# A change to a kernel

A Trainium2 kernel in raw Bass. Each change is traced through the code before it is run; then its result is given, and at the end why.

## The inputs

From the reference program:

~~~python
kernel_name = 'mk_cond_resid_d4_seqx_r8_c07b4d'
~~~

The reference program's inputs, by name, type and shape:

~~~text
x: float32 [32, 32, 256]
itok_B_1_198: int32 [32]
itok_B_0_6: int32 [32]
itok_Bx257_0_4111: int32 [32, 257]
itok_B_37_3939: int32 [32]
itok_B_0_15: int32 [32]
L0_cond_weights: float32 [200, 32, 32]
L1_cond_W: float32 [256, 256]
L1_cond_A: float32 [8, 16, 256]
L1_cond_Bm: float32 [8, 256, 16]
L1_cond_scalings: float32 [8]
L2_cond_Wq: float32 [256, 256]
L2_cond_Wk: float32 [128, 256]
L2_cond_Wv: float32 [128, 256]
L2_cond_Wo: float32 [256, 256]
L2_cond_q_norm_scale: float32 [32]
L2_cond_k_norm_scale: float32 [32]
L2_cond_k_blocks: float32 [4112, 4, 16, 32]
L2_cond_v_blocks: float32 [4112, 4, 16, 32]
L3_cond_W: float32 [16, 256, 256]
L3_cond_b: float32 [16, 256]
~~~

## The kernel

This version passes the check below. Parts that the changes do not touch are left out, as marked.

~~~python
from contextlib import ExitStack
import numpy as np
import concourse.bass as bass
from concourse import mybir
from concourse.alu_op_type import AluOpType as ALU
ACT = mybir.ActivationFunctionType
AX = mybir.AxisListType
F32 = mybir.dt.float32
BF16 = mybir.dt.bfloat16
I32 = mybir.dt.int32
P = 128
B, T, D = 32, 32, 256
KC = D // P
B4 = P // T
NT = B // B4
H, G, HD = 8, 4, 32
GS = H // G
KV = G * HD
BLOCK, WINDOW, NBLK = 16, 128, 257
SLOTS = 257
NPOOL = 16 * NBLK
SCALE = float(D) ** -0.5
EPS = 1e-6
THETA = 10000.0
ADAPTERS, RANK = 8, 16
EXPERTS = 16
NCOND = 200
KEYS = 160
KB = KEYS - P
WB = 11
WROWS = WB * BLOCK
SEQ_U = 11
UNITS = [(0, 11), (11, 11), (22, 10)]
NW = 3
NWI = B * NW
NEW0 = 0
WIN0 = NEW0 + B * T
NROWS = WIN0 + B * WROWS
BIG = 1e30
TURN, PV, TAIL = 6, 7, 12
AHEAD = 8
TWO_PI_HI = 6.28125
TWO_PI_MID = 0.0019350051879882812
TWO_PI_LO = 2 * np.pi - TWO_PI_HI - TWO_PI_MID
ROUND = 12582912.0
PI_SAFE = 3.1415925
EARLY = ("unit_seq", "unit_blk", "unit_row", "wr_seq", "wr_blk", "wr_row", "in_tile", "quad", "inv")
LATE = ("ident",)
# ... lines 49 to 55 left out
        parts = {
            "ident": np.eye(P),
            "iota": r(np.arange(KEYS)),
            "inv": r(inv.astype(np.float32)),
            "quad": c([[q // T == j for j in range(B4)] for q in p]),
            "in_tile": c(p % T),
# ... lines 62 to 74 left out
        parts = {**{k: parts[k] for k in EARLY}, **{k: v for k, v in parts.items() if k not in EARLY}}
# ... lines 76 to 84 left out
def program(nc, x, cond, adapter_idx, table, kv_lens, expert_ids, W0, W1, A1, B1, s1, Wq, Wk, Wv, Wo, q_norm, k_norm,
# ... lines 86 to 88 left out
    def sb(name, shape, dt=F32):
        return ctx.enter_context(nc.sbuf_tensor(name, shape, dt))
    def sem(name):
        return ctx.enter_context(nc.semaphore(name))
    with ctx:
        mix_rows = nc.dram_tensor("mix_rows", [B * T, T], F32).ap()
        kv_rows = nc.dram_tensor("kv_rows", [NROWS, 2 * KV], F32).ap()
        cst = sb("cst", [P, cols.width])
        def C(name, parts=P, a=0, b=None):
            lo, hi = cols.at[name]
            return cst[0:parts, lo + a:(hi if b is None else lo + b)]
        ident = C("ident")
        ones = sb("ones", [P, P])
        nat = sb("nat", [P, 2, 4, D])
# ... lines 103 to 105 left out
        WkvT = sb("WkvT", [P, KC, 2 * KV])
        WqT = sb("WqT", [P, KC, GS, KV])
        WoT = sb("WoT", [P, GS, D])
        AT = sb("AT", [P, KC, P])
        BT = sb("BT", [P, D])
        xin = sb("xin", [P, NT, D])
        mixw = sb("mixw", [P, NT, T])
        kvn = sb("kvn", [P, NT, 2 * KV])
        mixg = kvn[0:B, 0:4, :].rearrange("p n c -> p (n c)")
        mix = sb("mix", [P, NT, P])
        x1T = sb("x1T", [P, KC, B * T])
        qn = x1T[:, :, :].rearrange("p c r -> p (c r)").rearrange("p (n c) -> p n c", n=NT)
        x2T = sb("x2T", [P, KC, B * T])
        xaT = sb("xaT", [P, B * T])
        ksq = sb("ksq", [P, NT, KV])
        ksn = sb("ksn", [P, NT, KV])
        ssq = sb("ssq", [P, NT, H])
        rstd = sb("rstd", [P, NT, H])
        ssk = sb("ssk", [P, NT, G])
        rstdk = sb("rstdk", [P, NT, G])
        eps = sb("eps", [P, 1])
        blk = sb("blk", [P, 3, BLOCK * KV])
        qsq, qcs, qsn = (blk[:, i, :].rearrange("p (n c) -> p n c", n=NT) for i in range(3))
        blkp = sb("blkp", [P, 2, BLOCK * KV])
        lens_i = sb("lens_i", [P, B + 1], I32)
# ... lines 131 to 142 left out
        tab_i = sb("tab_i", [P, 4], I32)
# ... lines 144 to 151 left out
        rowA = sb("rowA", [P, B], I32)
# ... lines 153 to 161 left out
        hi = sb("hi", [P, B])
        sel8 = sb("sel8", [P, NT, B4])
        mask = sb("mask", [P, B, KEYS], BF16)
        NA = 16
        kvA = sb("kvA", [P, NA, 2 * KV])
        kvB_own = sb("kvB", [P, NT // 2, 2 * KV])
        VBD = xin[:, 0:4, :].rearrange("p n c -> p (n c)").rearrange("p (g b c) -> p g b c", g=2, b=B4)
        kvB = lambda g, c: kvB_own[:, g, c] if g < NT // 2 else xin[:, g, c]
        KT = sb("KT", [P, 2, B4, KEYS])
        QBD = sb("QBD", [P, 2, B4, G, GS * T])
        S = sb("S", [P, 2, 2, KEYS])
# ... lines 173 to 177 left out
        PTA = sb("PTA", [P, 3, 2, P])
        PTB = sb("PTB", [P, 2, 2, P])
        oT = sb("oT", [P, 2, B4, GS, T])
        x3T = sb("x3T", [P, 2, KC, P])
        NE = 4
# ... lines 183 to 185 left out
        bank = [ctx.enter_context(nc.psum_tensor(f"bank{i}", [P, 512], F32)) for i in range(8)]
        s_cst0 = sem("cst_early_loaded")
        s_cst, s_lens, s_cond, s_adp, s_ids, s_x = (sem(f"{n}_loaded") for n in ("cst", "lens", "cond", "adp", "ids", "x"))
        s_scal, s_norms, s_wo_l = sem("scal_loaded"), sem("norms_loaded"), sem("wo_loaded")
        s_w1, s_ab, s_kvw, s_qw = sem("w1_loaded"), sem("ab_loaded"), sem("kvw_loaded"), sem("qw_loaded")
        s_set = sem("constants_set")
        s_ix = sem("index_step")
        s_tidx, s_tab = sem("table_index_ready"), sem("table_read")
        s_mixg, s_mixs, s_mixw = sem("mix_gathered"), sem("mix_in_scratch"), sem("mix_loaded")
        s_kn, s_ksin, s_qn, s_qsin, s_pb = (sem(n) for n in ("k_scaled", "k_sines_ready", "q_scaled", "q_sines_ready", "tail_probs_ready"))
        s_bl = [sem(f"blocks_loaded{i}") for i in range(3)]
        s_perm = sem("blocks_permuted")
        s_winw = [sem(f"window_written{i}") for i in range(2)]
        s_neww = sem("new_rows_written")
        s_diag, s_brd, s_inr, s_cnt, s_val, s_nrow, s_rowf, s_rowT, s_rowi = (
            sem(n) for n in ("diagonals_ready", "blocks_broadcast", "writers_ready", "overwrites_counted", "valid_ready",
                             "new_row_found", "key_rows_ready", "key_rows_turned", "key_rows_int"))
        s_wt, s_wtA, s_wtD = sem("weights_turned"), sem("weights_kept_act"), sem("weights_kept_dve")
        s_mix = sem("mix_ready")
        s_l0, s_x1A, s_x1D = sem("mix_done"), sem("x1_kept_act"), sem("x1_kept_dve")
        s_xa, s_xas, s_l1, s_x2 = sem("down_done"), sem("down_kept"), sem("layer1_done"), sem("x2_kept")
        s_am = sem("adapter_mask_ready")
        s_kvp, s_kvk, s_qp, s_qk = sem("kv_projected"), sem("kv_kept"), sem("q_projected"), sem("q_kept")
        s_an, s_tr, s_rt = sem("angles_ready"), sem("trig_ready"), sem("rotation_ready")
        s_sqr, s_ss, s_rt2, s_nstep, s_rot2, s_kready, s_qready = (
            sem(n) for n in ("squares_ready", "sums_ready", "roots_ready", "norm_step", "rotated_half", "k_ready", "q_ready"))
        s_hi, s_dist, s_mask = sem("middles_ready"), sem("distances_ready"), sem("masks_ready")
        dist = lambda g: pr[:, g % 2, g // 2 % 2, :, :]
        s_kvA = [sem(f"kvA_loaded{i}") for i in range(NA)]
        s_kvB = [sem(f"kvB_loaded{i}") for i in range(NT)]
        s_kt, s_kta, s_ktb, s_qt = sem("k_turned"), sem("kA_kept"), sem("kB_kept"), sem("q_kept_diagonal")
        s_qz, s_vbd = sem("q_diagonal_zeroed"), sem("v_diagonal_ready")
        s_sc, s_mx, s_nb, s_exp, s_ri, s_pn = (sem(n) for n in (
            "scores_ready", "max_ready", "bias_ready", "exp_ready", "inverse_ready", "probs_ready"))
        s_pt, s_pts, s_pv, s_ot = sem("probs_turned"), sem("probs_kept"), sem("pv_done"), sem("o_kept")
# ... lines 221 to 225 left out
        q_heads = lambda h: qn[:, 4 * h:4 * h + 4, :].rearrange("p n (h e) -> p n h e", e=HD)
        of_half = lambda t, h: t[:, 4 * h:4 * h + 4, :].rearrange("p n (h e) -> p n h e", e=HD)
        k_sq, k_sin = (lambda h: of_half(ksq, h)), (lambda h: of_half(ksn, h))
        q_sq, q_cos, q_sin = (lambda h: of_half(qsq, h)), (lambda h: of_half(qcs, h)), (lambda h: of_half(qsn, h))
        table_of = lambda j, k, h, nh: rot[:, j, k, 4 * h:4 * h + 4, :].unsqueeze(2).broadcast_to([P, 4, nh, HD])
        turned = lambda m: m // B4 * (B4 + 1) + m % B4 + 2
        block = ctx.enter_context(nc.Block())
        pool_k = k_blocks.rearrange("n g o d -> n (g o d)")
        pool_v = v_blocks.rearrange("n g o d -> n (g o d)")
        LOADS = [(u, kv) for u in range(3) for kv in range(2)]
        out_rows = out.rearrange("b t d -> (b t) d").rearrange("(n p) d -> n p d", p=P)
        @block.sync
        def _(sp):
            sp.dma_start(cond_i[:, :], cond.unsqueeze(1)).then_inc(s_cond, 16)
            sp.dma_start(lens_i[:, 0:B], kv_lens.partition_broadcast(P)).then_inc(s_lens, 16)
            sp.dma_start(cst[:, 0:cols.early], consts[:, 0:cols.early]).then_inc(s_cst0, 16)
            sp.dma_start(nat[:, :, 0, :], W1.rearrange("(c p) d -> p c d", p=P)).then_inc(s_w1, 16)
            for j in range(2):
                sp.dma_start(xin[:, 4 * j:4 * j + 4, :],
                             x.rearrange("b c t -> (b c) t").rearrange("(n p) t -> p n t", p=P)[:, 4 * j:4 * j + 4, :]) \
                    .then_inc(s_x, 16)
            sp.wait_ge(s_mixg, 16)
            sp.dma_start(mix_rows.rearrange("(b c) d -> b (c d)", c=T), mixg).then_inc(s_mixs, 16)
            sp.wait_ge(s_mixs, 16)
            sp.dma_start(mixw[:, :, :], mix_rows.rearrange("(n p) d -> p n d", p=P)).then_inc(s_mixw, 16)
            sp.dma_start(nat[:, 0, 2, :], Wk).then_inc(s_kvw, 16)
            sp.dma_start(nat[:, 1, 2, :], Wv).then_inc(s_kvw, 16)
            sp.dma_start(nat[:, :, 1, :], Wq.rearrange("(c p) d -> p c d", p=P)).then_inc(s_qw, 16)
            for i, (u, kv) in enumerate(LOADS):
                b0, nb_ = UNITS[u]
                n = nb_ * WB
                sp.wait_ge(s_perm, i + 1)
                r0 = WIN0 + b0 * WROWS
                dst = kv_rows[r0:r0 + n * BLOCK, kv * KV:(kv + 1) * KV].rearrange("(p o) c -> p o c", o=BLOCK)
                sp.dma_start(dst, blkp[0:n, i % 2, :].rearrange("p (o c) -> p o c", o=BLOCK)).then_inc(s_winw[i % 2], 16)
            for h in range(2):
                sp.wait_ge(s_kready, h + 1)
                r0 = NEW0 + 4 * h * P
                sp.dma_start(kv_rows[r0:r0 + 4 * P, :].rearrange("(j p) c -> p j c", p=P),
                             kvn[:, 4 * h:4 * h + 4, :]).then_inc(s_neww, 16)
            sp.wait_ge(s_ids, 16)
            def expert(b):
                g = b // B4
                if b >= NE:
                    sp.wait_ge(s_l3, (b - NE) // B4 + 1)
                if g >= 2 and b % B4 == 0:
                    sp.wait_ge(s_res, g - 1)
                e = sp.value_load(ids_i[0:1, b:b + 1], min_val=0, max_val=EXPERTS - 1)
                sp.dma_start(We[:, b % NE, :, :], W3[bass.ds(e, 1), :, :].rearrange("e (c p) o -> p (e c) o", p=P)) \
                    .then_inc(s_we[b % NE], 16)
                sp.dma_start(be[T * (b % B4):T * (b % B4) + T, g % 2, :],
                             b3[bass.ds(e, 1), :].rearrange("e o -> (e o)").partition_broadcast(T)).then_inc(s_be[g % 2], 16)
            for b in range(NE):
                expert(b)
            nxt = NE
            for g in range(NT):
                while nxt < B and (nxt - NE) // B4 <= g and not (nxt % B4 == 0 and nxt // B4 - 1 > g):
                    expert(nxt)
                    nxt += 1
                sp.wait_ge(s_res, g + 1)
                sp.dma_start(out_rows[g], res[:, g % 2, :]).then_inc(s_out[g % 2], 16)
            assert nxt == B
            for j in range(2):
                sp.wait_ge(s_out[j], 16 * NT // 2)
        @block.gpsimd
        def _(pool):
# ... lines 292 to 296 left out
            pool.wait_ge(s_cond, 16)
            pool.indirect_dma_start(out=mixg, out_offset=None, in_=W0.rearrange("s c d -> s (c d)"),
                                    in_offset=bass.IndirectOffsetOnAxis(ap=cond_i[:, :], axis=0)).then_inc(s_mixg, 16)
            pool.wait_ge(s_tidx, 1)
            table_1 = table.rearrange("b s -> (b s)").unsqueeze(1)
            for u in range(4):
                n = UNITS[u][1] * WB if u < 3 else NWI
# ... lines 304 to 306 left out
            def load_blocks(i):
                u, kv = LOADS[i]
                n = UNITS[u][1] * WB
                if i >= 3:
                    pool.wait_ge(s_perm, i - 2)
                pool.indirect_dma_start(out=blk[0:n, i % 3, :], out_offset=None, in_=(pool_k, pool_v)[kv],
                                        in_offset=bass.IndirectOffsetOnAxis(ap=tab_i[0:n, u:u + 1], axis=0)).then_inc(s_bl[i % 3], 16)
            for i in range(3):
                load_blocks(i)
            for i in range(6):
                n = UNITS[LOADS[i][0]][1] * WB
                pool.wait_ge(s_bl[i % 3], 16 * (i // 3 + 1))
                if i >= 2:
                    pool.wait_ge(s_winw[i % 2], 16 * (i // 2))
                pool.tensor_copy(blkp[0:n, i % 2, :].rearrange("p (o g d) -> p g o d", o=BLOCK, g=G),
                                 blk[0:n, i % 3, :].rearrange("p (g o d) -> p g o d", g=G, o=BLOCK)).then_inc(s_perm, 1)
                if i + 3 < 6:
                    load_blocks(i + 3)
            for h in range(2):
                pool.wait_ge(s_kn, h + 1)
                pool.tensor_tensor(k_sin(h), k_heads(h), table_of(1, 1, h, G), ALU.mult).then_inc(s_ksin, 1)
            def gather_b(g):
                pool.indirect_dma_start(out=kvB(g, slice(0, 2 * KV)), out_offset=None, in_=kv_rows,
                                        in_offset=bass.IndirectOffsetOnAxis(ap=rowB[:, g:g + 1], axis=0)) \
                    .then_inc(s_kvB[g], 16)
            def gather_a(b):
                if b >= NA:
                    pool.wait_ge(s_pv, b - NA + 1)
                if b % B4 == 0:
                    gather_b(b // B4)
                pool.indirect_dma_start(out=kvA[:, b % NA, :], out_offset=None, in_=kv_rows,
                                        in_offset=bass.IndirectOffsetOnAxis(ap=rowA[:, b:b + 1], axis=0)).then_inc(s_kvA[b % NA], 16)
            pool.wait_ge(s_l0, 4)
            pool.wait_ge(s_rowi, 5)
            for j in range(2):
                pool.wait_ge(s_winw[j], 48)
            pool.wait_ge(s_neww, 32)
            for b in range(B4):
                gather_a(b)
            for h in range(2):
                pool.wait_ge(s_qn, h + 1)
                pool.tensor_tensor(q_sin(h), q_heads(h), table_of(0, 1, h, H), ALU.mult).then_inc(s_qsin, 1)
            for b in range(B4, AHEAD):
                gather_a(b)
            pool.wait_ge(s_cst0, 16)
            for n in range(B + 2):
                if n % B4 == 3 and n // B4 < NT:
                    g = n // B4
# ... lines 355 to 362 left out
                    pool.wait_ge(s_ri, k + 1)
                    pool.tensor_tensor(prB[:, k // B4 % 2, :, k % B4, :], pr[:, k // B4 % 2, :, k % B4, P:KEYS],
                                       ri[:, k % 8, :].unsqueeze(2).broadcast_to([P, 2, KB]), ALU.mult).then_inc(s_pb, 1)
                if n + AHEAD < B:
                    gather_a(n + AHEAD)
        @block.scalar
        def _(act):
            act.dma_start(cst[:, cols.early:], consts[:, cols.early:]).then_inc(s_cst, 16)
# ... lines 371 to 376 left out
            for j, w in enumerate((q_norm, k_norm)):
                act.dma_start(ns[:, j, 0, :], w.partition_broadcast(P)).then_inc(s_norms, 16)
            act.dma_start(ids_i[:, :], expert_ids.unsqueeze(0)).then_inc(s_ids, 16)
            for oc in range(KC):
                for s in range(GS):
                    act.dma_start(nat[:, oc, 3, s * KV:(s + 1) * KV].rearrange("p (g d) -> p g d", g=G),
                                  Wo[oc * P:(oc + 1) * P, :].rearrange("p (g s d) -> p s g d", g=G, s=GS)[:, s]) \
                        .then_inc(s_wo_l, 16)
            for k, (src, dst) in enumerate(((0, W1T), (2, WkvT), (4, WoT))):
                act.wait_ge(s_wt, src + 1)
                act.copy(dst[:, :, :], bank[src][:, :].rearrange("p (c o) -> p c o", c=2)).then_inc(s_wtA, 1)
            def distances(g):
                if g == 0:
                    act.wait_ge(s_hi, 1)
                if g >= 4:
                    act.wait_ge(s_mask, g - 3)
                for j in range(B4):
                    act.activation(dist(g)[:, j, :], C("iota"), ACT.Square, bias=hi[:, B4 * g + j:B4 * g + j + 1]) \
                        .then_inc(s_dist, 1)
# ... lines 396 to 400 left out
            for h in range(2):
                act.wait_ge(s_l0, 2 * h + 1)
                act.copy(x1T[:, 0, 512 * h:512 * h + 512], bank[(5, 0)[h]][:, :]).then_inc(s_x1A, 1)
            for g in range(NT // 2, NT):
                distances(g)
            for t in range(NT // 2):
                act.wait_ge(s_kvp, t + 1)
                b_ = bank[1 + t][:, :].rearrange("p (j c) -> p j c", j=2)
                act.copy(kvn[:, 2 * t:2 * t + 2, :], b_).then_inc(s_kvk, 1)
                act.activation(ksq[:, 2 * t:2 * t + 2, :], b_[:, :, 0:KV], ACT.Square).then_inc(s_kvk, 1)
            for h in range(2):
                act.wait_ge(s_ss, h + 1)
                act.activation(rstdk[:, 4 * h:4 * h + 4, :], ssk[:, 4 * h:4 * h + 4, :], ACT.Sqrt,
                               bias=eps[:, 0:1], scale=1.0 / HD).then_inc(s_rt2, 1)
            act.wait_ge(s_perm, 6)
            for t in range(NT // 2):
                act.wait_ge(s_qp, t + 1)
                b_ = bank[(5, 6, 0, 7)[t]][:, :].rearrange("p (j c) -> p j c", j=2)
                act.copy(qn[:, 2 * t:2 * t + 2, :], b_).then_inc(s_qk, 1)
                act.activation(qsq[:, 2 * t:2 * t + 2, :], b_, ACT.Square).then_inc(s_qk, 1)
            for h in range(2):
                act.wait_ge(s_ss, h + 3)
                act.activation(rstd[:, 4 * h:4 * h + 4, :], ssq[:, 4 * h:4 * h + 4, :], ACT.Sqrt,
                               bias=eps[:, 0:1], scale=1.0 / HD).then_inc(s_rt2, 1)
            def keep_q(g):
                act.wait_ge(s_kt, 2 * g + 2)
                if g >= 2:
                    act.wait_ge(s_sc, B4 * (g - 1))
                act.copy(KT[:, g % 2, :, P:KEYS], bank[2][:, 0:P].rearrange("p (b r) -> p b r", b=B4)).then_inc(s_ktb, 1)
                if g == 0:
                    act.wait_ge(s_qz, 2)
                for k in range(G):
                    q = slice(HD * k, HD * k + HD)
                    act.copy(QBD[q, g % 2, :, k, :].rearrange("p b (s t) -> p s b t", s=GS),
                             bank[2][q, P:P + 2 * P].rearrange("p (s b t) -> p s b t", s=GS, b=B4)).then_inc(s_qt, 1)
# ... lines 436 to 468 left out
        def _(dve):
            ix = [0]
            def step(ins):
                ix[0] += 1
                ins.then_inc(s_ix, 1)
                dve.wait_ge(s_ix, ix[0])
# ... lines 475 to 520 left out
            def masks(g):
                dve.wait_ge(s_dist, B4 * (g + 1))
                ts(mask[:, B4 * g:B4 * g + B4, :], dist(g), (WINDOW / 2) ** 2, -BIG, ALU.is_ge, ALU.mult).then_inc(s_mask, 1)
            for g in range(NT // 2):
                masks(g)
            dve.wait_ge(s_wt, 2)
            cp(AT[:, :, :], bank[1][:, 0:D].rearrange("p (c o) -> p c o", c=KC)).then_inc(s_wtD, 1)
            cp(BT[:, :], bank[1][:, D:2 * D]).then_inc(s_wtD, 1)
# ... lines 529 to 533 left out
            dve.wait_ge(s_scal, 16)
            step(cp(amask[:, :], adp_i[:, :]))
            ts(amask[:, :], amask[:, :], C("adapter"), scal[:, 0:1], ALU.is_equal, ALU.mult).then_inc(s_am, 1)
            for h in range(2):
                n4 = slice(4 * h, 4 * h + 4)
                dve.wait_ge(s_mixw, 16)
                for t in range(4 * h, 4 * h + 4):
                    tt(mix[:, t, :].rearrange("p (q d) -> p q d", q=B4),
                       mixw[:, t, :].unsqueeze(1).broadcast_to([P, B4, T]),
                       C("quad").unsqueeze(2).broadcast_to([P, B4, T]), ALU.mult).then_inc(s_ix, 1)
                ix[0] += 4
                dve.wait_ge(s_ix, ix[0])
                tt(mix[:, n4, :], mix[:, n4, :], ident.unsqueeze(1).broadcast_to([P, 4, P]), ALU.add).then_inc(s_mix, 1)
            dve.wait_ge(s_tab, 64)
            for u in range(4):
                n = UNITS[u][1] * WB if u < 3 else NWI
# ... lines 550 to 610 left out
                        tt(rot[:, j, k, :, e], trig[:, :, 1 - k, :],
                           ns[:, j, k, e].unsqueeze(1).broadcast_to([P, NT, HD // 2]), ALU.mult).then_inc(s_rt, 1)
            dve.wait_ge(s_rt, 8)
            for g in range(NT // 2, NT):
                masks(g)
            for k in range(4):
                oc, h = k % 2, k // 2
                dve.wait_ge(s_l1, k + 1)
                if k == 0:
# ... lines 620 to 625 left out
            for q in range(B4):
                ts(rowB[T * q:T * q + T, :], bank[7][0:KB, 240:240 + B].rearrange("p (n b) -> p n b", b=B4)[:, :, q],
                   1.0, None, ALU.subtract).then_inc(s_rowi, 1)
            nstep = [0]
            def nlink(ins):
                nstep[0] += 1
                ins.then_inc(s_nstep, 1)
                dve.wait_ge(s_nstep, nstep[0])
            def norm_rotate(j, h, nh, heads, sq, cosp, sinp, ss, rr, kept, scaled, sin_done, done):
                def sums():
                    dve.wait_ge(s_kvk if j else s_qk, kept)
                    dve.tensor_reduce(ss[:, 4 * h:4 * h + 4, :], sq, AX.X, ALU.add).then_inc(s_ss, 1)
                def scale_cos():
                    dve.wait_ge(s_rt2, h + 1 if j else h + 3)
                    nlink(dve.reciprocal(rr[:, 4 * h:4 * h + 4, :], rr[:, 4 * h:4 * h + 4, :]))
                    tt(heads, heads, rr[:, 4 * h:4 * h + 4, :].unsqueeze(3).broadcast_to([P, 4, nh, HD]), ALU.mult).then_inc(scaled, 1)
                    dve.wait_ge(scaled, h + 1)
                    nlink(tt(cosp, heads, table_of(j, 0, h, nh), ALU.mult))
                def add_halves():
                    e0, e1 = slice(0, HD // 2), slice(HD // 2, HD)
                    dve.wait_ge(sin_done, h + 1)
                    tt(heads[:, :, :, e0], cosp[:, :, :, e0], sinp[:, :, :, e1], ALU.add).then_inc(s_nstep, 1)
                    tt(heads[:, :, :, e1], cosp[:, :, :, e1], sinp[:, :, :, e0], ALU.add).then_inc(s_nstep, 1)
                    nstep[0] += 2
                    dve.wait_ge(s_nstep, nstep[0])
                    dve.sem_inc(done, 1)
                return sums, scale_cos, add_halves
            for j in (1, 0):
# ... lines 654 to 658 left out
                             for h in range(2)]
                parts[0][0]()
                parts[0][1]()
                parts[1][0]()
                parts[0][2]()
                parts[1][1]()
                parts[1][2]()
            def keep_k(g):
                dve.wait_ge(s_kt, 2 * g + 1)
                if g >= 2:
                    dve.wait_ge(s_sc, B4 * (g - 1))
                cp(KT[:, g % 2, :, 0:P], bank[1][:, :].rearrange("p (b r) -> p b r", b=B4)).then_inc(s_kta, 1)
            keep_k(0)
            dve.wait_ge(s_mask, NT)
            def normalise(n):
                dve.wait_ge(s_exp, 2 * n + 2)
                dve.reciprocal(ri[:, n % 8, :], rs[:, n % 8, :]).then_inc(s_ri, 1)
                dve.wait_ge(s_ri, n + 1)
                for u in range(2):
                    e_ = pr[:, n // B4 % 2, u, n % B4, 0:P]
                    ts(e_, e_, ri[:, n % 8, u:u + 1], None, ALU.mult).then_inc(s_pn, 1)
            for n in range(B + TAIL):
# ... lines 681 to 694 left out
                       bank[0][:, 0:D].rearrange("p (b c) -> p b c", b=B4)).then_inc(s_ot, 1)
                if 2 <= n < B + 2:
                    normalise(n - 2)
                if n % B4 == 1 and n // B4 + 1 < NT:
                    keep_k(n // B4 + 1)
                k = n - PV - 2
                if 0 <= k < B and k % B4 == B4 - 1:
                    g = k // B4
                    dve.wait_ge(s_wo, g + 1)
# ... lines 704 to 716 left out
        def _(pe):
            mm, tr = pe.matmul, pe.transpose
            pe.wait_ge(s_cst, 16)
            def turn_square(j, src, m, waits):
                for s, v in waits:
                    pe.wait_ge(s, v)
                for kc in range(KC):
                    for oc in range(KC):
                        c0 = kc * D + oc * P
                        i_ = tr(bank[j][:, c0:c0 + P], src[:, oc, m, kc * P:(kc + 1) * P], ident)
                i_.then_inc(s_wt, 1)
# ... lines 728 to 733 left out
            i_.then_inc(s_wt, 1)
            turn_square(2, nat, 2, [(s_kvw, 32)])
            turn_square(3, nat, 1, [(s_qw, 16)])
            pe.wait_ge(s_wo_l, 16 * KC * GS)
            for s in range(GS):
                for oc in range(KC):
                    c0 = s * D + oc * P
                    i_ = tr(bank[4][:, c0:c0 + P],
                            nat[:, oc, 3, s * KV:(s + 1) * KV], ident)
            i_.then_inc(s_wt, 1)
            for h in range(2):
                pe.wait_ge(s_mix, h + 1)
# ... lines 746 to 774 left out
            for j in range(WB):
                i_ = mm(bank[7][0:B, j * BLOCK:(j + 1) * BLOCK], hits[:, :, j], wr[0:NWI, 3, :], start=True, stop=True)
            i_.then_inc(s_nrow, 1)
            for k in range(4):
                oc, h = k % 2, k // 2
                o = bank[(4, 5, 6, 0)[k]]
                for kc in range(KC):
                    mm(o[:, :], W1T[:, kc, oc * P:(oc + 1) * P], x1T[:, kc, 512 * h:512 * h + 512], start=(kc == 0), stop=False)
                pe.wait_ge(s_xas, h + 1)
                mm(o[:, :], BT[:, oc * P:(oc + 1) * P], xaT[:, 512 * h:512 * h + 512], start=False, stop=True).then_inc(s_l1, 1)
            pe.wait_ge(s_rowf, 1)
            tr(bank[7][:, 200:200 + B], rows[:, 1, 0:P], ident[0:B, 0:B])
            tr(bank[7][0:KB, 240:240 + B], rows[:, 1, P:KEYS], ident[0:B, 0:B]).then_inc(s_rowT, 1)
            for t in range(NT):
                if t % 4 == 0:
                    pe.wait_ge(s_x2, 2 * (t // 4 + 1))
                if t == 0:
                    pe.wait_ge(s_xas, 2)
                for kc in range(KC):
                    i_ = mm(bank[1 + t // 2][:, (t % 2) * D:(t % 2) * D + D], x2T[:, kc, t * P:(t + 1) * P], WkvT[:, kc, :],
                            start=(kc == 0), stop=(kc == KC - 1))
                if t % 2:
                    i_.then_inc(s_kvp, 1)
            for t in range(NT):
                if t == 6:
                    pe.wait_ge(s_rowi, 5)
                for kc in range(KC):
# ... lines 802 to 805 left out
            def turn_k(g):
# ... lines 807 to 809 left out
                    pe.wait_ge(s_kvk, NT)
                for j in range(B4):
                    b = B4 * g + j
                    pe.wait_ge(s_kvA[b % NA], 16 * (b // NA + 1))
                    i_ = tr(bank[1][:, j * P:(j + 1) * P], kvA[:, b % NA, 0:KV], ident)
                i_.then_inc(s_kt, 1)
                if g >= 1:
                    pe.wait_ge(s_qt, G * g)
# ... lines 818 to 850 left out
            def pv(n):
# ... lines 852 to 859 left out
                for k in range(G):
                    o = bank[0][HD * k:HD * k + HD, j * GS * T:(j + 1) * GS * T]
                    c = slice(GS * T * (k % 2), GS * T * (k % 2) + GS * T)
                    v = slice(KV + HD * k, KV + HD * k + HD)
                    mm(o, kvA[:, n % NA, v], PTA[:, n % 3, k // 2, c], start=True, stop=False)
                    i_ = mm(o, VBD[:, g % 2, j, HD * k:HD * k + HD], PTB[:, g % 2, k // 2, c], start=False, stop=True)
                i_.then_inc(s_pv, 1)
            def project(g):
                pe.wait_ge(s_ot, g + 1)
                if g:
                    pe.wait_ge(s_res, g)
                else:
                    pe.wait_ge(s_qk, 8)
                for oc in range(KC):
                    for s in range(GS):
                        i_ = mm(bank[7][:, oc * P:(oc + 1) * P], WoT[:, s, oc * P:(oc + 1) * P], oT[:, g % 2, :, s, :],
                                start=(s == 0), stop=(s == GS - 1))
                i_.then_inc(s_wo, 1)
            def layer3(g):
                pe.wait_ge(s_x3, g + 1)
                o = bank[7][:, D:2 * D]
                for kc in range(KC):
                    mm(o[:, kc * P:(kc + 1) * P], x3T[:, g % 2, kc, :], ident, start=(kc == 0), stop=False, skip_group_check=True)
                for j in range(B4):
                    b = B4 * g + j
                    pe.wait_ge(s_we[b % NE], 16 * (b // NE + 1))
                    for kc in range(KC):
                        i_ = mm(o[T * j:T * j + T, :], x3T[:, g % 2, kc, T * j:T * j + T], We[:, b % NE, kc, :],
                                start=False, stop=(kc == KC - 1), skip_group_check=True)
                i_.then_inc(s_l3, 1)
# ... lines 890 to 909 left out
_INS = ["x", "itok_B_1_198", "itok_B_0_6", "itok_Bx257_0_4111", "itok_B_37_3939", "itok_B_0_15", "L0_cond_weights",
# ... lines 911 to 913 left out
def kernel(**inputs):
# ... lines 915 to 918 left out
    for name in _INS:
        a = np.ascontiguousarray(inputs[name])
        arrays[f"in_{name}"] = a
        args.append(nc.dram_tensor(f"in_{name}", a.shape, mybir.dt.from_np(a.dtype), kind="ExternalInput").ap())
    c = Columns().data
    arrays["in_consts"] = c
    args.append(nc.dram_tensor("in_consts", c.shape, F32, kind="ExternalInput").ap())
    args.append(nc.dram_tensor("out", (B, T, D), F32, kind="ExternalOutput").ap())
# ... lines 927 to 930 left out
~~~

## The check

Each version is built for the chip and then run in the instruction-level simulator with its race detector on. The run must end, and the outputs must be finite and agree with the reference within bounds. A version can fail by a data race, a semaphore race, a deadlock, NaN or inf, wrong values, a read of memory that it has not written, or a refusal by the build. The simulator fills memory that was never written with NaN and refuses most reads of bytes that still belong to an earlier tile. The race detector takes semaphore waits and drains, with what follows from them, as order. Queue order serves between TensorE's matmuls and transposes, except in the row-tile case below; on another engine it does not order a compute instruction's write after an earlier compute instruction's read, whatever the distance. It also counts as data races, when nothing orders them, two engines on one PSUM bank and 32-partition quadrant, reads included; two matmuls from different row tiles of one tiling mode into one bank and quadrant; and two Pool instructions in which different Q7 cores both read or both write the same 16 partitions, the cores being counted from each operand's start partition. A wait on an engine's compute instruction covers its earlier compute instructions. Most reads of SBUF or PSUM bytes last written under another tensor's name are refused, padding included.

## Change 1, to the kernel above

~~~diff
--- before.py
+++ after.py
@@ -119,11 +119,13 @@
         xaT = sb("xaT", [P, B * T])
         ksq = sb("ksq", [P, NT, KV])
         ksn = sb("ksn", [P, NT, KV])
+        wo_s = ksn[:, 0:4, :].rearrange("p (c s) d -> p c (s d)", c=KC)
         ssq = sb("ssq", [P, NT, H])
         rstd = sb("rstd", [P, NT, H])
         ssk = sb("ssk", [P, NT, G])
         rstdk = sb("rstdk", [P, NT, G])
         eps = sb("eps", [P, 1])
+        warm = sb("warm", [P, 2])
         blk = sb("blk", [P, 3, BLOCK * KV])
         qsq, qcs, qsn = (blk[:, i, :].rearrange("p (n c) -> p n c", n=NT) for i in range(3))
         blkp = sb("blkp", [P, 2, BLOCK * KV])
@@ -162,8 +164,13 @@
         hi = sb("hi", [P, B])
         sel8 = sb("sel8", [P, NT, B4])
         mask = sb("mask", [P, B, KEYS], BF16)
-        NA = 16
-        kvA = sb("kvA", [P, NA, 2 * KV])
+        kvA_own = sb("kvA", [P, B // 2, 2 * KV])
+        over_blkp = blkp[:, :, :].rearrange("p i c -> p (i c)").rearrange("p (b c) -> p b c", c=2 * KV)
+        kvA = lambda b, c: kvA_own[:, b, c] if b < B // 2 else over_blkp[:, b - B // 2, c]
+        over_kvA = kvA_own[:, :, :].rearrange("p b c -> p (b c)").rearrange("p (i c) -> p i c", i=2)
+        blk_src = [blk[:, 0, :], blk[:, 1, :], blk[:, 2, :], over_kvA[:, 0, :], over_kvA[:, 1, :],
+                   x2T[:, :, :].rearrange("p c r -> p (c r)")]
+        blk_dst = [blkp[:, 0, :], blkp[:, 1, :], blk[:, 0, :], blk[:, 1, :], blk[:, 2, :], blkp[:, 0, :]]
         kvB_own = sb("kvB", [P, NT // 2, 2 * KV])
         VBD = xin[:, 0:4, :].rearrange("p n c -> p (n c)").rearrange("p (g b c) -> p g b c", g=2, b=B4)
         kvB = lambda g, c: kvB_own[:, g, c] if g < NT // 2 else xin[:, g, c]
@@ -186,16 +193,16 @@
         bank = [ctx.enter_context(nc.psum_tensor(f"bank{i}", [P, 512], F32)) for i in range(8)]
         s_cst0 = sem("cst_early_loaded")
         s_cst, s_lens, s_cond, s_adp, s_ids, s_x = (sem(f"{n}_loaded") for n in ("cst", "lens", "cond", "adp", "ids", "x"))
-        s_scal, s_norms, s_wo_l = sem("scal_loaded"), sem("norms_loaded"), sem("wo_loaded")
+        s_scal, s_norms, s_wo_l, s_wop = (sem(n) for n in ("scal_loaded", "norms_loaded", "wo_loaded", "wo_permuted"))
         s_w1, s_ab, s_kvw, s_qw = sem("w1_loaded"), sem("ab_loaded"), sem("kvw_loaded"), sem("qw_loaded")
         s_set = sem("constants_set")
         s_ix = sem("index_step")
         s_tidx, s_tab = sem("table_index_ready"), sem("table_read")
         s_mixg, s_mixs, s_mixw = sem("mix_gathered"), sem("mix_in_scratch"), sem("mix_loaded")
         s_kn, s_ksin, s_qn, s_qsin, s_pb = (sem(n) for n in ("k_scaled", "k_sines_ready", "q_scaled", "q_sines_ready", "tail_probs_ready"))
-        s_bl = [sem(f"blocks_loaded{i}") for i in range(3)]
-        s_perm = sem("blocks_permuted")
-        s_winw = [sem(f"window_written{i}") for i in range(2)]
+        s_bl = [sem(f"blocks_loaded{i}") for i in range(6)]
+        s_perm = [sem(f"blocks_permuted{i}") for i in range(6)]
+        s_winw = [sem(f"window_written{i}") for i in range(6)]
         s_neww = sem("new_rows_written")
         s_diag, s_brd, s_inr, s_cnt, s_val, s_nrow, s_rowf, s_rowT, s_rowi = (
             sem(n) for n in ("diagonals_ready", "blocks_broadcast", "writers_ready", "overwrites_counted", "valid_ready",
@@ -211,7 +218,7 @@
             sem(n) for n in ("squares_ready", "sums_ready", "roots_ready", "norm_step", "rotated_half", "k_ready", "q_ready"))
         s_hi, s_dist, s_mask = sem("middles_ready"), sem("distances_ready"), sem("masks_ready")
         dist = lambda g: pr[:, g % 2, g // 2 % 2, :, :]
-        s_kvA = [sem(f"kvA_loaded{i}") for i in range(NA)]
+        s_kvA = [sem(f"kvA_loaded{i}") for i in range(B)]
         s_kvB = [sem(f"kvB_loaded{i}") for i in range(NT)]
         s_kt, s_kta, s_ktb, s_qt = sem("k_turned"), sem("kA_kept"), sem("kB_kept"), sem("q_kept_diagonal")
         s_qz, s_vbd = sem("q_diagonal_zeroed"), sem("v_diagonal_ready")
@@ -233,6 +240,10 @@
         pool_k = k_blocks.rearrange("n g o d -> n (g o d)")
         pool_v = v_blocks.rearrange("n g o d -> n (g o d)")
         LOADS = [(u, kv) for u in range(3) for kv in range(2)]
+        def permutation(i):
+            n = UNITS[LOADS[i][0]][1] * WB
+            return (blk_src[i][0:n, :].rearrange("p (g o d) -> p g o d", g=G, o=BLOCK),
+                    blk_dst[i][0:n, :].rearrange("p (o g d) -> p g o d", o=BLOCK, g=G))
         out_rows = out.rearrange("b t d -> (b t) d").rearrange("(n p) d -> n p d", p=P)
         @block.sync
         def _(sp):
@@ -251,13 +262,14 @@
             sp.dma_start(nat[:, 0, 2, :], Wk).then_inc(s_kvw, 16)
             sp.dma_start(nat[:, 1, 2, :], Wv).then_inc(s_kvw, 16)
             sp.dma_start(nat[:, :, 1, :], Wq.rearrange("(c p) d -> p c d", p=P)).then_inc(s_qw, 16)
-            for i, (u, kv) in enumerate(LOADS):
+            for i in (0, 2, 1, 3, 4, 5):
+                u, kv = LOADS[i]
                 b0, nb_ = UNITS[u]
                 n = nb_ * WB
-                sp.wait_ge(s_perm, i + 1)
+                sp.wait_ge(s_perm[i], 1)
                 r0 = WIN0 + b0 * WROWS
                 dst = kv_rows[r0:r0 + n * BLOCK, kv * KV:(kv + 1) * KV].rearrange("(p o) c -> p o c", o=BLOCK)
-                sp.dma_start(dst, blkp[0:n, i % 2, :].rearrange("p (o c) -> p o c", o=BLOCK)).then_inc(s_winw[i % 2], 16)
+                sp.dma_start(dst, blk_dst[i][0:n, :].rearrange("p (o c) -> p o c", o=BLOCK)).then_inc(s_winw[i], 16)
             for h in range(2):
                 sp.wait_ge(s_kready, h + 1)
                 r0 = NEW0 + 4 * h * P
@@ -297,6 +309,10 @@
             pool.wait_ge(s_cond, 16)
             pool.indirect_dma_start(out=mixg, out_offset=None, in_=W0.rearrange("s c d -> s (c d)"),
                                     in_offset=bass.IndirectOffsetOnAxis(ap=cond_i[:, :], axis=0)).then_inc(s_mixg, 16)
+            pool.wait_ge(s_wo_l, 16)
+            for oc in range(KC):
+                pool.tensor_copy(wo_s[:, oc, :].rearrange("p (s g d) -> p g s d", s=GS, g=G),
+                                 nat[:, oc, 3, :].rearrange("p (g s d) -> p g s d", g=G, s=GS)).then_inc(s_wop, 1)
             pool.wait_ge(s_tidx, 1)
             table_1 = table.rearrange("b s -> (b s)").unsqueeze(1)
             for u in range(4):
@@ -307,47 +323,40 @@
             def load_blocks(i):
                 u, kv = LOADS[i]
                 n = UNITS[u][1] * WB
-                if i >= 3:
-                    pool.wait_ge(s_perm, i - 2)
-                pool.indirect_dma_start(out=blk[0:n, i % 3, :], out_offset=None, in_=(pool_k, pool_v)[kv],
-                                        in_offset=bass.IndirectOffsetOnAxis(ap=tab_i[0:n, u:u + 1], axis=0)).then_inc(s_bl[i % 3], 16)
-            for i in range(3):
+                pool.indirect_dma_start(out=blk_src[i][0:n, :], out_offset=None, in_=(pool_k, pool_v)[kv],
+                                        in_offset=bass.IndirectOffsetOnAxis(ap=tab_i[0:n, u:u + 1], axis=0)).then_inc(s_bl[i], 16)
+            for i in range(6):
                 load_blocks(i)
-            for i in range(6):
-                n = UNITS[LOADS[i][0]][1] * WB
-                pool.wait_ge(s_bl[i % 3], 16 * (i // 3 + 1))
-                if i >= 2:
-                    pool.wait_ge(s_winw[i % 2], 16 * (i // 2))
-                pool.tensor_copy(blkp[0:n, i % 2, :].rearrange("p (o g d) -> p g o d", o=BLOCK, g=G),
-                                 blk[0:n, i % 3, :].rearrange("p (g o d) -> p g o d", g=G, o=BLOCK)).then_inc(s_perm, 1)
-                if i + 3 < 6:
-                    load_blocks(i + 3)
+            for i in (0, 1):
+                src, dst = permutation(i)
+                pool.wait_ge(s_bl[i], 16)
+                pool.tensor_copy(dst, src).then_inc(s_perm[i], 1)
             for h in range(2):
                 pool.wait_ge(s_kn, h + 1)
                 pool.tensor_tensor(k_sin(h), k_heads(h), table_of(1, 1, h, G), ALU.mult).then_inc(s_ksin, 1)
+            def sines_of_q(h):
+                pool.wait_ge(s_qn, h + 1)
+                pool.tensor_tensor(q_sin(h), q_heads(h), table_of(0, 1, h, H), ALU.mult).then_inc(s_qsin, 1)
             def gather_b(g):
                 pool.indirect_dma_start(out=kvB(g, slice(0, 2 * KV)), out_offset=None, in_=kv_rows,
                                         in_offset=bass.IndirectOffsetOnAxis(ap=rowB[:, g:g + 1], axis=0)) \
                     .then_inc(s_kvB[g], 16)
             def gather_a(b):
-                if b >= NA:
-                    pool.wait_ge(s_pv, b - NA + 1)
                 if b % B4 == 0:
                     gather_b(b // B4)
-                pool.indirect_dma_start(out=kvA[:, b % NA, :], out_offset=None, in_=kv_rows,
-                                        in_offset=bass.IndirectOffsetOnAxis(ap=rowA[:, b:b + 1], axis=0)).then_inc(s_kvA[b % NA], 16)
+                pool.indirect_dma_start(out=kvA(b, slice(0, 2 * KV)), out_offset=None, in_=kv_rows,
+                                        in_offset=bass.IndirectOffsetOnAxis(ap=rowA[:, b:b + 1], axis=0)).then_inc(s_kvA[b], 16)
             pool.wait_ge(s_l0, 4)
             pool.wait_ge(s_rowi, 5)
-            for j in range(2):
-                pool.wait_ge(s_winw[j], 48)
+            for i in range(6):
+                pool.wait_ge(s_winw[i], 16)
             pool.wait_ge(s_neww, 32)
+            sines_of_q(0)
             for b in range(B4):
                 gather_a(b)
-            for h in range(2):
-                pool.wait_ge(s_qn, h + 1)
-                pool.tensor_tensor(q_sin(h), q_heads(h), table_of(0, 1, h, H), ALU.mult).then_inc(s_qsin, 1)
             for b in range(B4, AHEAD):
                 gather_a(b)
+            sines_of_q(1)
             pool.wait_ge(s_cst0, 16)
             for n in range(B + 2):
                 if n % B4 == 3 and n // B4 < NT:
@@ -363,8 +372,9 @@
                     pool.wait_ge(s_ri, k + 1)
                     pool.tensor_tensor(prB[:, k // B4 % 2, :, k % B4, :], pr[:, k // B4 % 2, :, k % B4, P:KEYS],
                                        ri[:, k % 8, :].unsqueeze(2).broadcast_to([P, 2, KB]), ALU.mult).then_inc(s_pb, 1)
-                if n + AHEAD < B:
-                    gather_a(n + AHEAD)
+                for b in (AHEAD + 2 * n, AHEAD + 2 * n + 1):
+                    if b < B:
+                        gather_a(b)
         @block.scalar
         def _(act):
             act.dma_start(cst[:, cols.early:], consts[:, cols.early:]).then_inc(s_cst, 16)
@@ -377,11 +387,7 @@
             for j, w in enumerate((q_norm, k_norm)):
                 act.dma_start(ns[:, j, 0, :], w.partition_broadcast(P)).then_inc(s_norms, 16)
             act.dma_start(ids_i[:, :], expert_ids.unsqueeze(0)).then_inc(s_ids, 16)
-            for oc in range(KC):
-                for s in range(GS):
-                    act.dma_start(nat[:, oc, 3, s * KV:(s + 1) * KV].rearrange("p (g d) -> p g d", g=G),
-                                  Wo[oc * P:(oc + 1) * P, :].rearrange("p (g s d) -> p s g d", g=G, s=GS)[:, s]) \
-                        .then_inc(s_wo_l, 16)
+            act.dma_start(nat[:, :, 3, :], Wo.rearrange("(c p) d -> p c d", p=P)).then_inc(s_wo_l, 16)
             for k, (src, dst) in enumerate(((0, W1T), (2, WkvT), (4, WoT))):
                 act.wait_ge(s_wt, src + 1)
                 act.copy(dst[:, :, :], bank[src][:, :].rearrange("p (c o) -> p c o", c=2)).then_inc(s_wtA, 1)
@@ -401,27 +407,38 @@
             for h in range(2):
                 act.wait_ge(s_l0, 2 * h + 1)
                 act.copy(x1T[:, 0, 512 * h:512 * h + 512], bank[(5, 0)[h]][:, :]).then_inc(s_x1A, 1)
+            for i in (2, 3):
+                src, dst = permutation(i)
+                act.wait_ge(s_bl[i], 16)
+                act.wait_ge(s_perm[i - 2], 1)
+                act.copy(dst, src).then_inc(s_perm[i], 1)
             for g in range(NT // 2, NT):
                 distances(g)
+            act.wait_ge(s_set, 3)
+            act.activation(warm[:, 0:1], eps[:, 0:1], ACT.Sqrt)
             for t in range(NT // 2):
                 act.wait_ge(s_kvp, t + 1)
                 b_ = bank[1 + t][:, :].rearrange("p (j c) -> p j c", j=2)
                 act.copy(kvn[:, 2 * t:2 * t + 2, :], b_).then_inc(s_kvk, 1)
                 act.activation(ksq[:, 2 * t:2 * t + 2, :], b_[:, :, 0:KV], ACT.Square).then_inc(s_kvk, 1)
-            for h in range(2):
-                act.wait_ge(s_ss, h + 1)
-                act.activation(rstdk[:, 4 * h:4 * h + 4, :], ssk[:, 4 * h:4 * h + 4, :], ACT.Sqrt,
-                               bias=eps[:, 0:1], scale=1.0 / HD).then_inc(s_rt2, 1)
-            act.wait_ge(s_perm, 6)
+                if t % 2:
+                    h = t // 2
+                    act.wait_ge(s_ss, h + 1)
+                    act.activation(rstdk[:, 4 * h:4 * h + 4, :], ssk[:, 4 * h:4 * h + 4, :], ACT.Sqrt,
+                                   bias=eps[:, 0:1], scale=1.0 / HD).then_inc(s_rt2, 1)
+            for i in (2, 3, 4):
+                act.wait_ge(s_winw[i], 16)
             for t in range(NT // 2):
                 act.wait_ge(s_qp, t + 1)
                 b_ = bank[(5, 6, 0, 7)[t]][:, :].rearrange("p (j c) -> p j c", j=2)
                 act.copy(qn[:, 2 * t:2 * t + 2, :], b_).then_inc(s_qk, 1)
                 act.activation(qsq[:, 2 * t:2 * t + 2, :], b_, ACT.Square).then_inc(s_qk, 1)
-            for h in range(2):
-                act.wait_ge(s_ss, h + 3)
-                act.activation(rstd[:, 4 * h:4 * h + 4, :], ssq[:, 4 * h:4 * h + 4, :], ACT.Sqrt,
-                               bias=eps[:, 0:1], scale=1.0 / HD).then_inc(s_rt2, 1)
+                if t % 2:
+                    h = t // 2
+                    act.wait_ge(s_ss, h + 3)
+                    act.activation(rstd[:, 4 * h:4 * h + 4, :], ssq[:, 4 * h:4 * h + 4, :], ACT.Sqrt,
+                                   bias=eps[:, 0:1], scale=1.0 / HD).then_inc(s_rt2, 1)
+            act.activation(warm[:, 1:2], eps[:, 0:1], ACT.Exp)
             def keep_q(g):
                 act.wait_ge(s_kt, 2 * g + 2)
                 if g >= 2:
@@ -521,8 +538,17 @@
             def masks(g):
                 dve.wait_ge(s_dist, B4 * (g + 1))
                 ts(mask[:, B4 * g:B4 * g + B4, :], dist(g), (WINDOW / 2) ** 2, -BIG, ALU.is_ge, ALU.mult).then_inc(s_mask, 1)
-            for g in range(NT // 2):
-                masks(g)
+            for h in range(2):
+                n4 = slice(4 * h, 4 * h + 4)
+                dve.wait_ge(s_mixw, 16)
+                dve.wait_ge(s_cst, 16)
+                for t in range(4 * h, 4 * h + 4):
+                    tt(mix[:, t, :].rearrange("p (q d) -> p q d", q=B4),
+                       mixw[:, t, :].unsqueeze(1).broadcast_to([P, B4, T]),
+                       C("quad").unsqueeze(2).broadcast_to([P, B4, T]), ALU.mult).then_inc(s_ix, 1)
+                ix[0] += 4
+                dve.wait_ge(s_ix, ix[0])
+                tt(mix[:, n4, :], mix[:, n4, :], ident.unsqueeze(1).broadcast_to([P, 4, P]), ALU.add).then_inc(s_mix, 1)
             dve.wait_ge(s_wt, 2)
             cp(AT[:, :, :], bank[1][:, 0:D].rearrange("p (c o) -> p c o", c=KC)).then_inc(s_wtD, 1)
             cp(BT[:, :], bank[1][:, D:2 * D]).then_inc(s_wtD, 1)
@@ -534,16 +560,6 @@
             dve.wait_ge(s_scal, 16)
             step(cp(amask[:, :], adp_i[:, :]))
             ts(amask[:, :], amask[:, :], C("adapter"), scal[:, 0:1], ALU.is_equal, ALU.mult).then_inc(s_am, 1)
-            for h in range(2):
-                n4 = slice(4 * h, 4 * h + 4)
-                dve.wait_ge(s_mixw, 16)
-                for t in range(4 * h, 4 * h + 4):
-                    tt(mix[:, t, :].rearrange("p (q d) -> p q d", q=B4),
-                       mixw[:, t, :].unsqueeze(1).broadcast_to([P, B4, T]),
-                       C("quad").unsqueeze(2).broadcast_to([P, B4, T]), ALU.mult).then_inc(s_ix, 1)
-                ix[0] += 4
-                dve.wait_ge(s_ix, ix[0])
-                tt(mix[:, n4, :], mix[:, n4, :], ident.unsqueeze(1).broadcast_to([P, 4, P]), ALU.add).then_inc(s_mix, 1)
             dve.wait_ge(s_tab, 64)
             for u in range(4):
                 n = UNITS[u][1] * WB if u < 3 else NWI
@@ -611,8 +627,17 @@
                         tt(rot[:, j, k, :, e], trig[:, :, 1 - k, :],
                            ns[:, j, k, e].unsqueeze(1).broadcast_to([P, NT, HD // 2]), ALU.mult).then_inc(s_rt, 1)
             dve.wait_ge(s_rt, 8)
-            for g in range(NT // 2, NT):
+            for g in range(NT // 2):
                 masks(g)
+            for i in (4, 5):
+                src, dst = permutation(i)
+                dve.wait_ge(s_bl[i], 16)
+                if i == 4:
+                    dve.wait_ge(s_perm[2], 1)
+                else:
+                    dve.wait_ge(s_winw[0], 16)
+                cp(dst, src).then_inc(s_perm[i], 1)
+            dve.wait_ge(s_perm[5], 1)
             for k in range(4):
                 oc, h = k % 2, k // 2
                 dve.wait_ge(s_l1, k + 1)
@@ -626,6 +651,8 @@
             for q in range(B4):
                 ts(rowB[T * q:T * q + T, :], bank[7][0:KB, 240:240 + B].rearrange("p (n b) -> p n b", b=B4)[:, :, q],
                    1.0, None, ALU.subtract).then_inc(s_rowi, 1)
+            for g in range(NT // 2, NT):
+                masks(g)
             nstep = [0]
             def nlink(ins):
                 nstep[0] += 1
@@ -659,10 +686,14 @@
                              for h in range(2)]
                 parts[0][0]()
                 parts[0][1]()
-                parts[1][0]()
-                parts[0][2]()
-                parts[1][1]()
-                parts[1][2]()
+                if j:
+                    parts[1][0]()
+                    parts[0][2]()
+                    parts[1][1]()
+                    parts[1][2]()
+                else:
+                    parts[0][2]()
+                    parts[1][0]()
             def keep_k(g):
                 dve.wait_ge(s_kt, 2 * g + 1)
                 if g >= 2:
@@ -695,6 +726,10 @@
                        bank[0][:, 0:D].rearrange("p (b c) -> p b c", b=B4)).then_inc(s_ot, 1)
                 if 2 <= n < B + 2:
                     normalise(n - 2)
+                if n == 0:
+                    parts[1][1]()
+                if n == 2:
+                    parts[1][2]()
                 if n % B4 == 1 and n // B4 + 1 < NT:
                     keep_k(n // B4 + 1)
                 k = n - PV - 2
@@ -734,12 +769,12 @@
             i_.then_inc(s_wt, 1)
             turn_square(2, nat, 2, [(s_kvw, 32)])
             turn_square(3, nat, 1, [(s_qw, 16)])
-            pe.wait_ge(s_wo_l, 16 * KC * GS)
+            pe.wait_ge(s_wop, KC)
             for s in range(GS):
                 for oc in range(KC):
                     c0 = s * D + oc * P
                     i_ = tr(bank[4][:, c0:c0 + P],
-                            nat[:, oc, 3, s * KV:(s + 1) * KV], ident)
+                            wo_s[:, oc, s * KV:(s + 1) * KV], ident)
             i_.then_inc(s_wt, 1)
             for h in range(2):
                 pe.wait_ge(s_mix, h + 1)
@@ -775,27 +810,34 @@
             for j in range(WB):
                 i_ = mm(bank[7][0:B, j * BLOCK:(j + 1) * BLOCK], hits[:, :, j], wr[0:NWI, 3, :], start=True, stop=True)
             i_.then_inc(s_nrow, 1)
-            for k in range(4):
+            def layer1(k):
                 oc, h = k % 2, k // 2
                 o = bank[(4, 5, 6, 0)[k]]
                 for kc in range(KC):
                     mm(o[:, :], W1T[:, kc, oc * P:(oc + 1) * P], x1T[:, kc, 512 * h:512 * h + 512], start=(kc == 0), stop=False)
                 pe.wait_ge(s_xas, h + 1)
                 mm(o[:, :], BT[:, oc * P:(oc + 1) * P], xaT[:, 512 * h:512 * h + 512], start=False, stop=True).then_inc(s_l1, 1)
+            def project_kv(h):
+                pe.wait_ge(s_x2, 2 * (h + 1))
+                pe.wait_ge(s_xas, 2)
+                for t in range(4 * h, 4 * h + 4):
+                    for kc in range(KC):
+                        i_ = mm(bank[1 + t // 2][:, (t % 2) * D:(t % 2) * D + D], x2T[:, kc, t * P:(t + 1) * P], WkvT[:, kc, :],
+                                start=(kc == 0), stop=(kc == KC - 1))
+                    if t % 2:
+                        i_.then_inc(s_kvp, 1)
+            layer1(0)
+            layer1(1)
             pe.wait_ge(s_rowf, 1)
             tr(bank[7][:, 200:200 + B], rows[:, 1, 0:P], ident[0:B, 0:B])
             tr(bank[7][0:KB, 240:240 + B], rows[:, 1, P:KEYS], ident[0:B, 0:B]).then_inc(s_rowT, 1)
+            layer1(2)
+            project_kv(0)
+            layer1(3)
+            project_kv(1)
             for t in range(NT):
-                if t % 4 == 0:
-                    pe.wait_ge(s_x2, 2 * (t // 4 + 1))
-                if t == 0:
-                    pe.wait_ge(s_xas, 2)
-                for kc in range(KC):
-                    i_ = mm(bank[1 + t // 2][:, (t % 2) * D:(t % 2) * D + D], x2T[:, kc, t * P:(t + 1) * P], WkvT[:, kc, :],
-                            start=(kc == 0), stop=(kc == KC - 1))
-                if t % 2:
-                    i_.then_inc(s_kvp, 1)
-            for t in range(NT):
+                if t == 4:
+                    pe.wait_ge(s_x2, 4)
                 if t == 6:
                     pe.wait_ge(s_rowi, 5)
                 for kc in range(KC):
@@ -810,8 +852,8 @@
                     pe.wait_ge(s_kvk, NT)
                 for j in range(B4):
                     b = B4 * g + j
-                    pe.wait_ge(s_kvA[b % NA], 16 * (b // NA + 1))
-                    i_ = tr(bank[1][:, j * P:(j + 1) * P], kvA[:, b % NA, 0:KV], ident)
+                    pe.wait_ge(s_kvA[b], 16)
+                    i_ = tr(bank[1][:, j * P:(j + 1) * P], kvA(b, slice(0, KV)), ident)
                 i_.then_inc(s_kt, 1)
                 if g >= 1:
                     pe.wait_ge(s_qt, G * g)
@@ -861,7 +903,7 @@
                     o = bank[0][HD * k:HD * k + HD, j * GS * T:(j + 1) * GS * T]
                     c = slice(GS * T * (k % 2), GS * T * (k % 2) + GS * T)
                     v = slice(KV + HD * k, KV + HD * k + HD)
-                    mm(o, kvA[:, n % NA, v], PTA[:, n % 3, k // 2, c], start=True, stop=False)
+                    mm(o, kvA(n, v), PTA[:, n % 3, k // 2, c], start=True, stop=False)
                     i_ = mm(o, VBD[:, g % 2, j, HD * k:HD * k + HD], PTB[:, g % 2, k // 2, c], start=False, stop=True)
                 i_.then_inc(s_pv, 1)
             def project(g):
~~~

### Trace

1. The diff, hunk by hunk.
- `wo_s` is a view of `ksn[:, 0:4]`; `warm` is new.
- `kvA` becomes a function over `kvA_own` (b<16) and `blkp` (b>=16); `blk_src`/`blk_dst` place six loads over `blk`, `kvA_own`, `x2T`, `blkp`.
- `s_wop` is new; `s_bl`, `s_perm`, `s_winw` become six each, `s_kvA` 32.
- sync: window stores in order 0,2,1,3,4,5.
- Pool: Wo permutation, six ungated loads, permutations 0 and 1, `sines_of_q` split around gathers, faster gathers.
- Activation: one Wo DMA, permutations 2 and 3, warm Sqrt/Exp, roots interleaved with keeps.
- Vector: mix earlier, masks later, permutations 4 and 5, q half 1 finished inside the main loop.
- TensorE: Wo turned from `wo_s`; layer1 and K/V projection interleaved; `kvA(b, ...)`.

2. Shapes. `ksn[:, 0:4, :]` is 4x128, viewed as 2x256. `kvA_own` holds 16x256=4096 floats, or two loads of 16x128=2048; `x2T` is 2x1024=2048. `blkp` is 2x2048=4096, giving 16 slots of 256, indexed by b-16 from 0 to 15. All views keep their tensor's own name, so the other-name rule is not touched. Growth is 8 bytes of `warm`. Semaphores gain under 30.

3. Wo. The old layout put (s g d) into `nat` from Wo (g s d). The new copy reads `nat` as g s d and writes `wo_s` through "(s g d) -> p g s d": same values. Pool waits `s_wo_l` 16 from a single DMA; TensorE waits `s_wop` 2. Both operands are SBUF, legal for Pool. Does Pool's later `k_sin(0)` overwrite `wo_s` under TensorE? It waits `s_kn` 1, which follows `s_rt2`, `s_ss`, `s_kvk`, `s_kvp`, all behind the Wo transposes on TensorE. Closed.

4. Six loads. Sources 0,1,2 are `blk`, 3 and 4 `kvA_own`, 5 `x2T`; none has a printed earlier user. Permutation 2 writes `blk0`: it waits `s_bl[2]` and `s_perm[0]`, the reader of `blk0`. Permutation 3 writes `blk1` after `s_perm[1]`. Permutation 4 writes `blk2` after `s_perm[2]`, its reader. Permutation 5 writes `blkp0` after `s_winw[0]` 16, so store 0 has read it. Rows are 121,121,121,121,110,110, written and read alike.

5. Reuse afterwards. `x2T` is rewritten in the Vector k loop: `dve.wait_ge(s_perm[5], 1)` stands before it. Gathers into `kvA_own` and `blkp` follow all six `s_winw` at 16; stores 3 and 4 imply their permutations, and stores 0,1,5 have read `blkp`. `qsq` on `blk0` is written after `s_winw[2]`, with 3 and 4 waited in the same place. `qcs` on `blk1` follows `s_qk`, hence that wait; `qsn` on `blk2` follows Pool's six waits. The removed `s_pv` gate is not needed: each b has its own slot. Each semaphore has a single producer reaching 16, so no two DMAs mix increments, the hazard the Trainium skill's DMA page describes.

6. Does permutation 5 deadlock with the stores? sync sends 0 first, then needs permutations 2,1,3,4,5. Permutation 5 needs only store 0. Activation's permutations need Pool's 0 and 1 and `s_l0` 3; Pool's need loads only. Vector's need `s_perm[2]`. Store 5 comes before the `s_kready` waits, and permutation 5 before K. No cycle.

7. Mix and masks. Mix now waits `s_mixw` and `s_cst`, covering `ident`; its `ix` count moves with it. Masks 0..3 come after `s_rt` 8: `distances(0..3)` need no mask. No trig appears in the printed run from x1 to `keep_q`, so trig lies earlier, and `distances(4)` waiting for `s_mask` 1 does not block it. Masks 4..7 follow `rowB`; Activation reaches `distances(4..7)` after permutation 3, which needs nothing of that. The dist slots 0..3 are reused by g=4..7 after `s_mask` 1..4. Closed.

8. TensorE interleave. layer1 uses banks 4,5,6,0; `project_kv(0)` banks 1,2 after `s_x2` 2, `project_kv(1)` banks 3,4 after `s_x2` 4. Bank 4's layer1(0) result has then been read. Bank 0's layer1(3) result is also read before the q loop. Row transposes in bank 7 come after layer1(1); the next printed write waits `s_rowi` 5. The `s_rowf` producer is left out. Vector's k=0 and 1 need only layer1(0) and (1), so nothing printed closes a cycle. `qn` over `x1T` is written after `s_qp`, behind `s_x2` 4.

9. Interleaved roots. Activation keeps t=0,1 (`s_kvk`=4) then waits `s_ss` 1. Half 0 is tiles 0..3, exactly these. The `kept` argument is left out; half 0 needs 4 and the names agree with that. For q: `s_qk`=4, then `s_ss` 3, given after both K sums. Vector's masks 4..7 precede, and `distances` precede on Activation. t=2 needs `s_kvp` 3, behind `s_x2` 4, reached on Vector before K sums.

10. q half 1. Vector: sums0, scale0, add0 (`s_qsin` 1), sums1, `keep_k(0)`, then n=0 scale1, n=2 add1. Pool does sine 0 before gathers, gathers 0..7, then sine 1 after `s_qn` 2. `keep_k(0)` needs slots 0..3 and `keep_k(1)` at n=1 slots 4..7, both gathered before sine 1. At n=2 `normalise(0)` precedes add1 and needs only exp. If `turn_k(0)` demanded `s_qready` 2, n=0 would hang; that line is left out, while half 1 starts at group 4.

11. `s_qready` 1 now implies only `s_qk` 4, not 8. Banks 0 and 7 may still be under Activation's reading. Does TensorE write them? Bank 7 is closed by `project` waiting `s_qk` 8. Bank 0 belongs to pv, which uses probabilities that Activation exponentiates after its q copies in program order, with waits covering earlier instructions. The score banks are left out.

12. `warm`. Sqrt and Exp take SBUF input and write separate columns that nobody reads. `eps` is read after `s_set` 3; its producers are left out, so this rests on an unseen line.

13. No printed fault remains. The riskiest new access is the Vector write of `x2T` over load 5, closed by `dve.wait_ge(s_perm[5], 1)`; next is the early q half, with its hidden waits in `turn_k`. The forecast is that the version passes, with residual risk of a hang or a race in the left-out lines.

Verdict before the run: it passes the check (chance of passing: 84 in 100).

### Result

The version passed the check.

## Why change 1 passed

A near version deadlocked:

~~~text
DeadlockException: Deadlock detected!
simulate(): machine quiescent with 30 timeline(s) still parked — deadlock:
  core 0 I-1136: parked on SemWait { wait: SyncWait { sync_type: semaphore, id: 224, ant_name: Some("k_turned"), wait_mode: sem_ge_imm, wait_value: Some(4), wait_reg: None }, receive_overhead_ns: 8 }
  core 0 I-160: parked on SemWait { wait: SyncWait { sync_type: semaphore, id: 242, ant_name: Some("layer3_done"), wait_mode: sem_ge_imm, wait_value: Some(1), wait_reg: None }, receive_overhead_ns: 0 }
[cut]
~~~

From that version to this one:

~~~diff
--- before.py
+++ after.py
@@ -355,7 +355,7 @@
             for b in range(B4):
                 gather_a(b)
-            sines_of_q(1)
             for b in range(B4, AHEAD):
                 gather_a(b)
+            sines_of_q(1)
             pool.wait_ge(s_cst0, 16)
             for n in range(B + 2):
@@ -727,10 +727,10 @@
                 if 2 <= n < B + 2:
                     normalise(n - 2)
-                if n % B4 == 1 and n // B4 + 1 < NT:
-                    keep_k(n // B4 + 1)
-                if n == 1:
+                if n == 0:
                     parts[1][1]()
                 if n == 2:
                     parts[1][2]()
+                if n % B4 == 1 and n // B4 + 1 < NT:
+                    keep_k(n // B4 + 1)
                 k = n - PV - 2
                 if 0 <= k < B and k % B4 == B4 - 1:
~~~

The weak place is the deferred second half of q, which ties Pool, Vector and TensorE in a ring. `turn_k(1)` transposes slots 4 to 7 after `pe.wait_ge(s_kvA[b], 16)`, and only then raises `s_kt` to 3. `keep_k(1)` at n=1 waits for that 3. Pool's `sines_of_q(1)` waits for `s_qn` 2, which `parts[1][1]()` supplies.

In the near version Pool ran `sines_of_q(1)` before gathers 4 to 7, and Vector ran `keep_k(1)` before `parts[1][1]()` at n=1. So Pool waited on Vector, Vector on TensorE, and TensorE on gathers queued behind Pool's wait. The message shows `k_turned` parked for 4, which is `keep_q(1)`'s `2 * g + 2`: `turn_k(1)` never finished. The `layer3_done` wait for 1 is likely sync's `expert(4)`, a victim downstream. `keep_q(1)` is on Activation, also downstream: the lines shown print none of the three waits of the ring, which follows from the code.

This version breaks the ring twice: gathers 4 to 7 precede `sines_of_q(1)`, and `parts[1][1]()` runs at n=0, ahead of `keep_k(1)`. Either move alone cuts this ring; neither alone was run. The rule comes from the code: each engine here takes its stream in order, so work behind an unmet wait cannot meet it. The kernel before change 1 finished all q parts before `keep_k(0)`.

The trace in hindsight. The forecast was right. Step 10 decided it: gathers 0 to 7 come before sine 1, so `keep_k(1)` has its slots, and scale 1 comes at n=0. It did not spell out the ring that the opposite orders would form. Steps 4 to 6 close the six loads, their reuse and the store order.



Steps 7 to 12 rested partly on left-out lines, among them the place of the trig, `turn_k`'s waits, the score banks, the `kept` argument, the producers of `s_rowf` and of `s_set`. The pass settles for the simulator that none of these hangs or races; it settles nothing about the chip.

To carry over. When part of a computation is deferred into a later loop, follow each in-order engine's next wait to its producer and check that no needed gather or increment is queued behind another engine's wait in the same ring.
